# A change to a kernel

A Trainium2 kernel in raw Bass. Each change is traced through the code before it is run; then its result is given, and at the end why.

## The kernel

This version passes the check below. Parts that the changes do not touch are left out, as marked.

~~~python
from contextlib import ExitStack
import numpy as np
import concourse.bass as bass
from concourse import mybir
ALU = mybir.AluOpType
ACT = mybir.ActivationFunctionType
AX_X = mybir.AxisListType.X
F32 = mybir.dt.float32
F32R = mybir.dt.float32r
I32 = mybir.dt.int32
P = 128
NB, L, D = 8, 512, 128
NJ = L // P
NT = NB * NJ
# ... lines 15 to 19 left out
NE, EF = 16, 64
NG, EG = 4, NE // 4
TOPG, TOPK = 2, 4
NH = NT // 2
NPAIR = 6
NS = NE * EF // P + 1
FW = NS * P
QKV = 3 * D
QKVG = QKV + NE
# ... lines 29 to 32 left out
ROUTE_EPS = 1e-6
SCALE = HD ** -0.5
NSLOT = 2 * NJ
TH = NB // 2
NBIAS = QKV + 2 * D + QKVG
NROOT = 5 * NJ
NPART = (NS - 1) // 2
EXP_BITS = 0x7F800000
MARK = -2.0
NONE = -3.0
def build(nc, d, out):
    with ExitStack() as ctx:
        def sb(name, shape, dt=F32):
            return ctx.enter_context(nc.sbuf_tensor(name, shape, dt))
        early = ctx.enter_context(ExitStack())
        def sba(name, shape, dt=F32):
            return early.enter_context(nc.sbuf_tensor(name, shape, dt))
        def bank(name):
            return ctx.enter_context(nc.psum_tensor(name, [P, 512], F32))
        def sem(name):
            return ctx.enter_context(nc.semaphore(name))
        def bc(ap, axis, n):
            ap = ap.unsqueeze(axis)
            shape = list(ap.shape)
            shape[axis] = n
            return ap.to_broadcast(shape)
        def f32(ap):
            return ap.bitcast(F32)
        def after(eng, s, n):
            if isinstance(n, int) and n <= 0:
                return
            eng.wait_ge(s, n)
        x = sb("x", [P, NB, NJ, D])
        ident = sb("ident", [P, P])
        qkv2 = sb("qkv2", [P, NB, NJ, QKVG])
        xT_hi = sb("xT_hi", [P, NB, NJ, P], F32R)
        xT_lo = sb("xT_lo", [P, NB, NJ, P], F32R)
        w1_hi = sb("w1_hi", [P, FW], F32R)
        w1_lo = sb("w1_lo", [P, FW], F32R)
        w3_hi = sb("w3_hi", [P, FW], F32R)
        w3_lo = sb("w3_lo", [P, FW], F32R)
# ... lines 74 to 79 stand in the diff
        rope_a = sba("rope_a", [P, NJ, 2 * D])
        rope_b = sba("rope_b", [P, NJ, 2 * D])
        xn = sba("xn", [P, 2, NJ, D])
        xnT = sba("xnT", [P, NJ, P])
        mxy = sba("mxy", [P, NJ, D])
        mxm = sba("mxm", [P, NJ, D])
        g_qk = sba("g_qk", [P, 2, D])
        g_out = sba("g_out", [P, D])
        headmask = sba("headmask", [P, D + H])
        wout = sba("wout", [P, D])
        wd = sba("wd", [P, D])
        wdT = sba("wdT", [P, D])
        wmx_s = sba("wmx_s", [P, 2, NBLK])
        ones_raw = sba("ones_raw", [P, P])
        ones2 = sba("ones2", [P, P], F32R)
        wmx, b_raw, b_hi = (qkv2[:, b].rearrange("p j f -> p (j f)") for b in range(NB - 3, NB))
        b_raw, b_hi = (t[0:2, 0:NBIAS] for t in (b_raw, b_hi))
        b_sel = sba("b_sel", [2, 2])
        bias2 = sba("bias2", [P, NBIAS], F32R)
        bias_qkv = bias2[:, 0:QKV]
        bias_out = bias2[:, QKV:QKV + D]
        bias_ffn = bias2[:, QKV + D:QKV + 2 * D]
        bias_l1 = bias2[:, QKV + 2 * D:NBIAS]
        A2 = sba("A2", [RANK, 2, D])
        B2 = sba("B2", [RANK, 2, D])
        dir2 = sba("dir2", [P, 2, D])
        mag2 = sba("mag2", [P, 2])
        vu_sq = sba("vu_sq", [P, 2, D])
        vu_ss = sba("vu_ss", [P, 2])
        vu_n = sba("vu_n", [P, 4, 2])
        w_l1 = sba("w_l1", [P, QKVG])
        wl1_hi = sba("wl1_hi", [P, QKVG], F32R)
        wl1_lo = sba("wl1_lo", [P, QKVG], F32R)
        bst = sba("bst", [P, 2, NJ, 6])
        mv = sba("mv", [P, 2, NJ, 2])
        root = sba("root", [P, 5, NROOT])
        shift = sba("shift", [P, 2, NJ])
        ss = sba("ss", [P, NROOT - 2 * NJ])
        sq_dump = sba("sq_dump", [P, NJ, D])
# ... lines 119 to 140 left out
        table = nc.dram_tensor("comb_table", (NE, 2, NJ, TH, P), F32).ap()
# ... lines 142 to 186 left out
        rms_value = sem("rms_value")
        rooted = sem("rooted")
        rsqrt_step = sem("rsqrt_step")
        LNV, RSQ = 2, 5
        xn_ready = sem("xn_ready")
        xnT_ps = sem("xnT_ps")
        xnT_ready = sem("xnT_ready")
        mx_scale = sem("mx_scale")
        mx_y = sem("mx_y")
        mx_m = sem("mx_m")
        mx_q = sem("mx_q")
        xd_ready = sem("xd_ready")
        xdT_ps = sem("xdT_ps")
        xdT_ready = sem("xdT_ready")
        qkv_ps = sem("qkv_ps")
        qkv_act = sem("qkv_act")
        qkv_rope = sem("qkv_rope")
        rope_sum = sem("rope_sum")
        feat_ready = sem("feat_ready")
        qfT_ps = sem("qfT_ps")
        qfT_ready = sem("qfT_ready")
        vk_ps = sem("vk_ps")
        vk_ready = sem("vk_ready")
        num_ps = sem("num_ps")
        den_step = sem("den_step")
        attn_ready = sem("attn_ready")
        attnT_ps = sem("attnT_ps")
        attnT_ready = sem("attnT_ready")
        out_ps = sem("out_ps")
        out_sq = sem("out_sq")
        ffn_ps = sem("ffn_ps")
        proj_scaled = sem("proj_scaled")
        l0_ready = sem("l0_ready")
        x1_ready = sem("x1_ready")
        xn2_ready = sem("xn2_ready")
        xn2T_ps = sem("xn2T_ps")
        xn2T_hi = sem("xn2T_hi")
        xn2T_lo = sem("xn2T_lo")
# ... lines 225 to 233 stand in the diff
        top = sb("top", [P, NH, 8])
        chosen = sb("chosen", [P, NH, NE])
        wsel = sb("wsel", [P, NH, NE + 1])
        wsum = sb("wsum", [P, 2, NH])
        comb = sb("comb", [P, NT, NE])
        combT = sb("combT", [P, 2, 2, P])
        cw = sb("cw", [P, NPART, 2, TH * P])
        prod_qk = sb("prod_qk", [P, 2, NB, D])
        prod_pv = sb("prod_pv", [P, 2, D, NB])
        psum_p = sb("psum_p", [P, 2, TH, H])
        att = sb("att", [P, TH, D])
        attT = sb("attT", [P, TH, P])
        fin = sb("fin", [P, 2, TH, D])
        sg = sb("sg", [P, 512])
        sgc = sb("sgc", [P, 2, 512])
        hid = sb("hid", [P, 3, 512])
        scr = sb("scr", [P, 2, TH, H, NB])
# ... lines 251 to 256 stand in the diff
        combT_ready = sem("combT_ready")
        g_ps = sem("g_ps")
        u_ps = sem("u_ps")
        sg_ready = sem("sg_ready")
        sgc_ready = sem("sgc_ready")
        hid_ready = sem("hid_ready")
        y_ps = sem("y_ps")
        x_biased = sem("x_biased")
        qk_prod = sem("qk_prod")
        qk_red = sem("qk_red")
        s_max = sem("s_max")
        s_sub = sem("s_sub")
        p_ready = sem("p_ready")
        pv_prod = sem("pv_prod")
        pv_red = sem("pv_red")
        p_sum = sem("p_sum")
        att_ready = sem("att_ready")
        attT_ps = sem("attT_ps")
        attT_ready = sem("attT_ready")
        yback_ps = sem("yback_ps")
        fin_ready = sem("fin_ready")
        fin_free = sem("fin_free")
        stored = sem("stored")
        STEPS = NB + 4
        DEPTH = 5
        def chunk(i, k):
            c = i - k
            return c if not isinstance(i, int) or 0 <= c < NB else None
        def run(i, k, part):
            c = chunk(i, k)
            if c is not None:
                part(c)
        LAST_L1 = NB - 3
        def run_next(i, k, part):
            c = chunk(i, k)
            if c is not None and not (isinstance(c, int) and c >= LAST_L1):
                part(c)
        def run_end(i, k, part):
# ... lines 295 to 301 left out
        def pipeline(eng, step, last_step=None):
            for i in range(STEPS - 1):
                step(i)
            (last_step or step)(STEPS - 1)
        def at(i, n):
            return isinstance(i, int) and i == n
        def after_first(i):
            return not isinstance(i, int) or i > 0
        def before_last(i):
            return not isinstance(i, int) or i < STEPS - 1
        def upto(c):
            return min(c, NB) if isinstance(c, int) else c
# ... lines 314 to 322 left out
        END = NSLOT - 1
# ... lines 324 to 328 left out
        sc_bank = Q2[:, 0:NH * NE].rearrange("p (t e) -> p t e", e=NE)
# ... lines 330 to 345 left out
        def _(sp):
# ... lines 347 to 365 left out
            sp.dma_start(x[:, 2:NB], xv[:, 2:NB]).then_inc(ld_x[2], 16)
# ... lines 367 to 380 left out
            def keep_comb(half):
                sp.wait_ge(combT_ready, half + 1)
                settle(sp)
                for k in range(1 if half == 0 else 2):
                    for b in range(2):
                        sp.dma_start(table[:, half, :, 2 * k + b, :].rearrange("e j p -> j e p"),
                                     combT[NJ * NE * b:NJ * NE * (b + 1), half, k, :]).then_inc(comb_kept, 16)
# ... lines 388 to 393 left out
            def spread(n, q):
# ... lines 395 to 398 left out
                for r in range(2):
                    j, half = place(n)
                    src = table[4 * q + r:4 * q + r + 3:2, half, j].rearrange("s b p -> s (b p)")
# ... lines 402 to 414 left out
            def store(n):
                sp.wait_ge(fin_ready, n + 1)
                settle(sp)
                j, half = place(n)
                sp.dma_start(ov[:, TH * half:TH * half + TH, j, :], fin[:, n % 2]).then_inc(stored, 16)
# ... lines 420 to 431 left out
            j, half = place(END)
            for h in range(2):
                sp.wait_ge(fin_ready, END + 1 + h)
                settle(sp)
                ts = slice(TH // 2 * h, TH // 2 * (h + 1))
                sp.dma_start(ov[:, TH * half + TH // 2 * h:TH * half + TH // 2 * (h + 1), j, :], fin[:, END % 2, ts])\
                    .then_inc(stored, 16)
            sp.wait_ge(stored, 16 * (NSLOT + 1))
        def exp_of(act):
            def run(n):
                act.wait_ge(s_sub, n + 1)
                after(act, pv_prod, TH * n)
                after(act, p_sum, 2 * n)
                act.activation(prob[:, :, :, :], scr[:, n % 2], ACT.Exp, scale=SCALE).then_inc(p_ready, 1)
            return run
        @block.scalar
        def _(act):
# ... lines 449 to 453 left out
            act.activation(vu_n[:, 0, :], ones_raw[:, 0:2], ACT.Sqrt)
# ... lines 455 to 469 left out
            def vu_norm():
                act.wait_ge(vu_norm_ps, 1)
                act.activation(vu_n[:, 0, :], T1[:, 0:2], ACT.Sqrt).then_inc(vu_root, 1)
# ... lines 473 to 475 left out
            def weights_of_step(i):
                if at(i, 2):
                    vu_squares()
                if at(i, 4):
                    high_part(wl1_hi[:, :], w_l1[:, :], wl1_scaled, 1, wl1_hi_ready)
                if at(i, 2):
                    high_part(w1_hi[:, :], wraw[:, :], ld_w1, 32, w1_hi_ready)
                if at(i, 3):
# ... lines 484 to 492 left out
            def xn2_tiles(half):
                return lambda c: normalise_tiles(xn2, x[:, c], 1, (2 * half, 2 * half + 1)).then_inc(xn2_ready, 1)
# ... lines 495 to 514 left out
                    act.activation(v_ext[:, j, 0:D], q[:, 2 * D:QKV], ACT.Copy).then_inc(qkv_act, 1)
                return part
            def out_squares(c):
                act.wait_ge(out_ps, c + 1)
                for j in range(NJ):
                    a = act.activation(sq_dump[:, j, :], ND0[:, j * D:(j + 1) * D], ACT.Square,
                                       accum_out=ss[:, 2 * NJ + j:2 * NJ + j + 1])
                a.then_inc(out_sq, 1)
            def l1_tile(j):
                def part(c):
                    evac(qkv2[:, c, j, :], l1_bank(c, j)[:, 0:QKVG], (l1_ps, NJ * c + j + 1), [], l1_kept)
                return part
            def sigmoid(h):
                act.wait_ge(l1_kept, NH * (h + 1))
                b = slice(TH * h, TH * h + TH)
                src = qkv2[:, b, :, QKV:QKVG].rearrange("p b j e -> p (b j) e")
                act.activation(sc[:, NH * h:NH * h + NH, :], src, ACT.Sigmoid).then_inc(r_sig, 1)
                if h == 1:
                    act.activation(sc_bank, src, ACT.Sigmoid).then_inc(r_sig, 1)
            def norms_rooted(i):
                act.wait_ge(ln_value, LNV * (i + 1))
                act.wait_ge(rms_value, i + 1)
                act.activation(root[:, 1, :], root[:, 0, :], ACT.Sqrt).then_inc(rooted, 1)
            def step(i):
                if i == 1:
                    xnT_evac(0)
                norms_rooted(i)
                if i == STEPS - 2:
                    for j in range(1, NJ):
                        l1_tile(j)(i - 5)
                if i == 3:
                    vu_norm()
                if i > 1:
                    run(i, 1, xnT_evac)
                run(i, 2, xdT_evac)
                weights_of_step(i)
                run_next(i, 5, l1_tile(2))
                act.wait_ge(rsqrt_step, RSQ * (i + 1))
                run(i, 4, xn2_tiles(0))
# ... lines 554 to 559 stand in the diff
                run(i, 1, qkv_tile(0))
                run(i, 1, qkv_tile(1))
# ... lines 562 to 573 stand in the diff
                run(i, 4, l1_tile(0))
                run(i, 2, out_squares)
                if i == STEPS - 3:
                    return
                run(i, 4, l1_tile(1))
                run_end(i, 4, l1_tile(2))
                run_end(i, 4, l1_tile(3))
                if at(i, 1):
                    evac(wdT[:, :], ND1[:, 0:P], (wdT_ps, 1), [], wdT_ready)
            def combT_evac(h):
                act.wait_ge(combT_ps, h + 1)
                act.activation(combT[:, h], comb_bank(h)[:, 0:2 * P].rearrange("p (k f) -> p k f", k=2), ACT.Copy)\
                    .then_inc(combT_ready, 1)
            def last_step(i):
                norms_rooted(i)
                l1_tile(0)(NB - 2)
                l1_tile(1)(NB - 2)
                act.wait_ge(rsqrt_step, RSQ * (i + 1))
                xn2_tiles(0)(NB - 1)
                xn2_tiles(1)(NB - 1)
                l1_tile(2)(NB - 2)
                l1_tile(3)(NB - 2)
                xn2T_hi_evac(NB - 1)
                combT_evac(0)
                act.activation(vu_n[:, 0, :], vu_n[:, 0, :], ACT.Sigmoid)
                for j in range(NJ):
                    l1_tile(j)(NB - 1)
            pipeline(act, step, last_step)
            sigmoid(1)
            exp_done = exp_of(act)
            def gate(n, s):
                act.wait_ge(g_ps, NS * n + s + 1)
                if s == 0:
                    after(act, hid_ready, NS * (n - 1) + 1)
                gated = gate_bank(n, s) if s > 0 else sg
                act.activation(gated[:, :], gate_bank(n, s)[:, :], ACT.Silu).then_inc(sg_ready, 1)
            def attT_evac(u):
                evac(attT[:, :, :], tiles(ND1), (attT_ps, u + 1), [(yback_ps, u)], attT_ready)
            act.wait_ge(ld_w2, 64)
# ... lines 613 to 624 left out
        def _(pool):
# ... lines 626 to 628 left out
            at = 0
            for name, w in (("bqkv", QKV), ("bout", D), ("bffn", D)):
                pool.dma_start(b_raw[:, at:at + w], d[name].partition_broadcast(2)).then_inc(ld_bias, 16)
                at += w
            pool.dma_start(b_raw[:, at:at + QKVG], d["bl1"].partition_broadcast(2)).then_inc(ld_bias, 16)
# ... lines 634 to 640 left out
                pool.wait_ge(wd_round, 2)
                pool.tensor_tensor(wb, m2.rearrange("p (g f) -> p g f", f=MXB), bc(wmx_s[:, 0, :], 2, MXB),
                                   ALU.mult).then_inc(wd_ready, 1)
            def mx_over_scale(c):
                pool.wait_ge(xn_ready, c + 1)
                pool.wait_ge(mx_scale, 3 * c + 3)
                pool.tensor_tensor(blocks(mxy), blocks(xn[:, c % 2]), bc(amax[:, 2, :], 2, MXB), ALU.mult)\
                    .then_inc(mx_y, 1)
            def mx_round(c):
                pool.wait_ge(mx_m, 2 * c + 2)
                pool.tensor_tensor(mxy[:, :, :], mxy[:, :, :], mxm[:, :, :], ALU.add).then_inc(mx_q, 1)
                pool.wait_ge(mx_q, 2 * c + 1)
                pool.tensor_tensor(mxy[:, :, :], mxy[:, :, :], mxm[:, :, :], ALU.subtract).then_inc(mx_q, 1)
                pool.wait_ge(mx_q, 2 * c + 2)
                after(pool, xdT_ps, c)
                pool.tensor_tensor(blocks(xd), blocks(mxy), bc(amax[:, 1, :], 2, MXB), ALU.mult)\
                    .then_inc(xd_ready, 1)
            def rope_add(c):
                after(pool, feat_ready, c)
                after(pool, qfT_ps, c)
                for h in range(2):
                    js = slice(2 * h, 2 * h + 2)
                    pool.wait_ge(qkv_rope, NJ * c + 2 * h + 2)
                    pool.tensor_tensor(rope_ab[:, js].rearrange("p j n f -> p j (n f)"), rope_a[:, js, :],
                                       rope_b[:, js, :], ALU.add).then_inc(rope_sum, 1)
            def residual(c):
                pool.wait_ge(l0_ready, c + 1)
                settle(pool)
                pool.tensor_tensor(x[:, c], x[:, c], l0_sum[:, :, :], ALU.add).then_inc(x1_ready, 1)
            def biased(c):
                if c == 0:
                    pool.wait_ge(ld_w2, 64)
                pool.wait_ge(xn2_ready, 2 * c + 2)
                pool.tensor_tensor(x[:, c], x[:, c], bc(bout2[:, :], 1, NJ), ALU.add).then_inc(x_biased, 1)
            def low_part(dst, src, hi, hi_ready, ready):
                pool.wait_ge(hi_ready, 1)
                pool.tensor_tensor(dst, src, f32(hi), ALU.subtract).then_inc(ready, 1)
            def step(i):
# ... lines 679 to 685 stand in the diff
                run(i, 3, residual)
                run(i, 1, mx_round)
                if i == 1:
                    weight_rounded()
                run(i, 1, rope_add)
            pipeline(pool, step)
            def product_qk(n, t, j, half):
                after(pool, qk_red, TH * n + t - 1)
                settle(pool)
                pool.tensor_tensor(prod_qk[:, t % 2], bc(qkv2[:, TH * half + t, j, 0:D], 1, NB),
                                   qkv2[:, :, j, D:2 * D], ALU.mult).then_inc(qk_prod, 1)
            def products_pv(n, j):
                pool.wait_ge(p_ready, n + 1)
                for t in range(TH):
                    u = TH * n + t
                    after(pool, pv_red, u - 1)
                    settle(pool)
                    pool.tensor_tensor(
                        prod_pv[:, t % 2].rearrange("p (h e) b -> p b h e", e=HD),
                        bc(prob[:, t].rearrange("p h b -> p b h"), 3, HD),
                        qkv2[:, :, j, 2 * D:QKV].rearrange("p b (h e) -> p b h e", e=HD),
                        ALU.mult).then_inc(pv_prod, 1)
            pool.wait_ge(combT_ready, 1)
            settle(pool)
# ... lines 710 to 720 stand in the diff
                heads = lambda a: a[:, :, :].rearrange("p t (h e) -> p t h e", e=HD)
                pool.tensor_tensor(heads(att), heads(att), bc(psum_p[:, 1], 3, HD), ALU.mult)\
                    .then_inc(att_ready, 1)
            def less_max(n):
                pool.wait_ge(s_max, n + 1)
                pool.tensor_tensor(scr[:, n % 2], scr[:, n % 2], bc(smax[:, :, :], 3, NB), ALU.subtract)\
                    .then_inc(s_sub, 1)
            def unit(n):
                def next_qk(t):
# ... lines 730 to 735 stand in the diff
                next_qk(2)
                next_qk(3)
                normalise(n)
            for n in range(NSLOT):
                unit(n)
        @block.tensor
        def _(pe):
            def transposes(bank_, src, n=NJ, rows=P, signal=None):
                for j in range(n):
                    t = pe.transpose(bank_[0:rows, j * P:(j + 1) * P], src(j), ident[:, :])
                t.then_inc(signal, 1)
            def mm(o, lhsT, rhs, start, stop):
                return pe.matmul(o, lhsT, rhs, start=start, stop=stop)
            pe.wait_ge(ld_const, 32)
            pe.wait_ge(ones_set, 2)
            def weights_l1():
                pe.wait_ge(wd_ready, 1)
                pe.transpose(ND1[:, 0:P], wd[:, :], ident[:, :]).then_inc(wdT_ps, 1)
                pe.wait_ge(ld_dora, 160)
                for n in range(2):
                    t = mm(ND0[:, n * D:(n + 1) * D], A2[:, n, :], B2[:, n, :], True, True)
                t.then_inc(vu_ps, 1)
            def vu_norm():
                pe.wait_ge(vu_sq_ready, 1)
                mm(T1[:, 0:2], ones_raw[:, :], vu_ss[:, :], True, True).then_inc(vu_norm_ps, 1)
            def xd_transposes(c):
                pe.wait_ge(xd_ready, c + 1)
                if at(c, 1):
                    pe.wait_ge(vu_root, 1)
                transposes(T1, lambda j: xd[:, j, :], signal=xdT_ps)
            def xn_transposes(c):
                pe.wait_ge(xn_ready, c + 1)
                after(pe, attnT_ready, c - 1)
                transposes(T0, lambda j: xn[:, c % 2, j, :], signal=xnT_ps)
            def qf_transposes(c):
                pe.wait_ge(rope_sum, 2 * c + 2)
                pe.wait_ge(xdT_ready, c + 1)
                transposes(T1, lambda j: rope_ab[:, j, 0, :], signal=qfT_ps)
# ... lines 774 to 827 left out
            def l1_tile(j):
                def part(c):
# ... lines 830 to 832 left out
                    if at(c, 0) and j == 0:
                        pe.wait_ge(wl1_ready, 1)
                    if isinstance(c, int) and c >= LAST_L1:
                        pe.wait_ge(l1_kept, max(NJ * c + j - 2, NJ * LAST_L1))
                        pe.wait_ge(qkv_act, NT)
# ... lines 838 to 844 left out
            def comb_transposes(h):
                pe.wait_ge(comb_ready, h + 1)
                transposes(comb_bank(h), lambda k: comb[:, NH * h + 2 * NJ * k:NH * h + 2 * NJ * (k + 1), :]
                           .rearrange("p t e -> p (t e)"), n=2, signal=combT_ps)
            def step(i):
# ... lines 850 to 862 left out
                if at(i, STEPS - 1):
# ... lines 864 to 870 left out
                if at(i, 1):
                    weights_l1()
                if at(i, 2):
                    vu_norm()
            pipeline(pe, step)
            pe.wait_ge(xn2T_lo, NB)
            pe.wait_ge(combT_ready, 1)
            pe.wait_ge(l1_kept, NT - 1)
# ... lines 879 to 882 left out
            def down(n, s):
# ... lines 884 to 888 left out
                for t in range(TH):
# ... lines 890 to 901 left out
            def attention_product(n):
                pe.wait_ge(attT_ready, n + 1)
                for t in range(TH):
                    o = slice(t * P, (t + 1) * P)
                    m = mm(YB[n % 2][:, o], attT[:, t, :], wout2[:, :], False, t == TH - 1)
                m.then_inc(yback_ps, 1)
            def gate(n, s):
                j, half = place(n)
                hi = xT_hi[:, TH * half:TH * half + TH, j, :]
                lo = xT_lo[:, TH * half:TH * half + TH, j, :]
                at = routed_slice(s) % NS
                w = slice(at * P, (at + 1) * P)
                if n == 0 and s == 2:
                    pe.wait_ge(l1_kept, NT)
# ... lines 916 to 925 left out
            def up(n, s):
                j, half = place(n)
                hi = xT_hi[:, TH * half:TH * half + TH, j, :]
                lo = xT_lo[:, TH * half:TH * half + TH, j, :]
                at = routed_slice(s) % NS
                w = slice(at * P, (at + 1) * P)
# ... lines 932 to 956 left out
        def _(dve):
# ... lines 958 to 983 left out
            def rsqrt(i):
                at = RSQ * i
                dve.wait_ge(rooted, i + 1)
                V.reciprocal(root[:, 2, :], root[:, 1, :]).then_inc(rsqrt_step, 1)
                dve.wait_ge(rsqrt_step, at + 1)
                V.tensor_tensor(root[:, 3, :], root[:, 2, :], root[:, 2, :], ALU.mult).then_inc(rsqrt_step, 1)
                dve.wait_ge(rsqrt_step, at + 2)
                V.scalar_tensor_tensor(root[:, 3, :], root[:, 3, :], -0.5, root[:, 0, :], ALU.mult, ALU.mult)\
                    .then_inc(rsqrt_step, 1)
                dve.wait_ge(rsqrt_step, at + 3)
                V.scalar_tensor_tensor(root[:, 4, :], root[:, 3, :], 1.5, root[:, 2, :], ALU.add, ALU.mult)\
                    .then_inc(rsqrt_step, 1)
                dve.wait_ge(rsqrt_step, at + 4)
# ... lines 997 to 1043 left out
            def vu_scaled(k):
                dve.wait_ge(vu_root, 1)
                V.tensor_scalar(vu_n[:, 1, :], vu_n[:, 0, :], 1e-8, None, ALU.add).then_inc(w_step, 1)
                dve.wait_ge(w_step, k + 1)
                V.reciprocal(vu_n[:, 2, :], vu_n[:, 1, :]).then_inc(w_step, 1)
                dve.wait_ge(w_step, k + 2)
                V.tensor_tensor(vu_n[:, 3, :], vu_n[:, 2, :], mag2[:, :], ALU.mult).then_inc(w_step, 1)
                dve.wait_ge(w_step, k + 3)
                for n in range(2):
                    w = w_l1[:, 2 * n * D:(2 * n + 1) * D]
                    t = V.tensor_scalar(w, w, vu_n[:, 3, n:n + 1], None, ALU.mult)
# ... lines 1055 to 1108 left out
            def attention(c):
                dve.wait_ge(num_ps, c + 1)
                V.scalar_tensor_tensor(den[:, 0], bc(qk_norms(1)[:, :, 0], 2, H), DEN_EPS, NUM[:, :, D:D + H],
                                       ALU.mult, ALU.add).then_inc(den_step, 1)
                dve.wait_ge(den_step, 2 * c + 1)
                V.reciprocal(den[:, 1], den[:, 0]).then_inc(den_step, 1)
                dve.wait_ge(den_step, 2 * c + 2)
                V.tensor_tensor(attn[:, :, :].rearrange("p j (h e) -> p j h e", e=HD),
                                NUM[:, :, 0:D].rearrange("p j (h e) -> p j h e", e=HD),
                                bc(den[:, 1], 3, HD), ALU.mult).then_inc(attn_ready, 1)
            def projection_scaled(c):
                if c == 0:
                    dve.wait_ge(ld_wout, 32)
                for j in range(NJ):
                    t = V.scalar_tensor_tensor(l0_sum[:, j, :], ND0[:, j * D:(j + 1) * D],
                                               root[:, 4, 4 * NJ + j:4 * NJ + j + 1], g_out[:, :],
                                               ALU.mult, ALU.mult)
                t.then_inc(proj_scaled, 1)
            def plus_ffn(c):
                dve.wait_ge(proj_scaled, c + 1)
                dve.wait_ge(ffn_ps, c + 1)
                V.tensor_tensor(l0_sum[:, :, :], l0_sum[:, :, :], tiles(ND1), ALU.add).then_inc(l0_ready, 1)
            def xn2T_lo_part(c):
                dve.wait_ge(xn2T_hi, c + 1)
                V.tensor_tensor(xT_lo[:, c], tiles(T1), f32(xT_hi[:, c]), ALU.subtract)\
                    .then_inc(xn2T_lo, 1)
            r_done = [0]
            def step_of(ins):
                ins.then_inc(r_step, 1)
                r_done[0] += 1
            def routed():
                dve.wait_ge(r_step, r_done[0])
            def by_group(a):
                return a.rearrange("p t (g e) -> p (t g) e", e=EG)
            def scores_of(h):
                return sc[:, NH * h:NH * h + NH, :]
            def route_pairs(h):
                dve.wait_ge(r_sig, h + 1)
                s4 = by_group(scores_of(h))
# ... lines 1148 to 1161 stand in the diff
                    if g > 0:
                        a = V.tensor_tensor(above[:, :, g, 0:g], gv[:, :, 0:g], own(g), ALU.is_ge)
                    if g < NG - 1:
                        a = V.tensor_tensor(above[:, :, g, g + 1:NG], gv[:, :, g + 1:NG], own(NG - 1 - g), ALU.is_gt)
                step_of(a)
            def route_limits(h):
                routed()
                step_of(V.tensor_reduce(rank[:, :], above[:, :, :, :].rearrange("p t g f -> p (t g) f"), AX_X, ALU.add))
            def route_masked(h):
                routed()
                if h == 1:
                    dve.wait_ge(r_sig, 3)
                scores = (scores_of(0), sc_bank)[h]
                step_of(V.scalar_tensor_tensor(by_group(masked[:, :, :]), bc(rank[:, :], 2, EG), -3.0,
                                               by_group(scores), ALU.mult, ALU.min))
            def route_top(h):
                routed()
                for t in range(NH):
                    m = V.max(top[:, t, :], masked[:, t, :])
                step_of(m)
                routed()
                step_of(V.memset(top[:, :, TOPK:8], NONE))
            def route_chosen(h, part, parts):
                if part == 0:
                    routed()
                for t in range(NH // parts * part, NH // parts * (part + 1)):
                    m = V.match_replace(chosen[:, t, :], top[:, t, :], masked[:, t, :], MARK)
                if part == parts - 1:
                    step_of(m)
            def route_weights(h):
                routed()
                step_of(V.scalar_tensor_tensor(wsel[:, :, 0:NE], chosen[:, :, :], MARK,
                                               sc[:, NH * h:NH * h + NH, :], ALU.is_equal, ALU.mult))
            def route_sums(h):
                routed()
                step_of(V.tensor_reduce(wsum[:, 0, :], wsel[:, :, :], AX_X, ALU.add))
            def route_parts(h):
                routed()
                step_of(V.reciprocal(wsum[:, 1, :], wsum[:, 0, :]))
            def route_comb(h):
                routed()
                V.tensor_tensor(comb[:, NH * h:NH * h + NH, :], wsel[:, :, 0:NE], bc(wsum[:, 1, :], 2, NE), ALU.mult)\
# ... lines 1204 to 1209 stand in the diff
                    rope_table(0)
                    bias_rows()
                run(i, 2, features)
                run(i, 3, projection_scaled)
                if at(i, 3):
                    vu_scaled(k_l0[0])
                run(i, 1, mx_scales)
# ... lines 1217 to 1230 stand in the diff
                run(i, 1, rope_tile(0))
                run(i, 1, rope_tile(1))
                run(i, 1, mx_magic)
                if i == 1:
                    weights_l0()
                run(i, 2, attention)
                run(i, 1, rope_tile(2))
                run(i, 1, rope_tile(3))
                run(i, 4, xn2T_lo_part)
                run(i, -1, stats(0, stats1_ready))
# ... lines 1241 to 1255 stand in the diff
                u = TH * n + t
                dve.wait_ge(qk_prod, u + 1)
                if t == 0:
                    after(dve, p_ready, n - 1)
                V.tensor_reduce(scr[:, n % 2, t].rearrange("p h b -> p b h"), prod_qk[:, t % 2].rearrange("p b (h e) -> p b h e", e=HD), AX_X,
                                ALU.add).then_inc(qk_red, 1)
            def row_max(n):
                dve.wait_ge(qk_red, TH * n + TH)
                V.tensor_reduce(smax[:, :, :], scr[:, n % 2], AX_X, ALU.max)\
                    .then_inc(s_max, 1)
            def values(n, t):
                u = TH * n + t
                dve.wait_ge(pv_prod, u + 1)
                if t == 0:
                    after(dve, attT_ps, n)
                V.tensor_reduce(att[:, t], prod_pv[:, t % 2], AX_X, ALU.add)\
                    .then_inc(pv_red, 1)
            def sum_of_p(n):
                dve.wait_ge(p_ready, n + 1)
                after(dve, att_ready, n)
                V.tensor_reduce(psum_p[:, 0], prob[:, :, :, :], AX_X, ALU.add)\
                    .then_inc(p_sum, 1)
            def over_sum(n):
                dve.wait_ge(p_sum, 2 * n + 1)
                V.reciprocal(psum_p[:, 1], psum_p[:, 0]).then_inc(p_sum, 1)
            pipeline(dve, step)
            UB = (T0, T1)
            def weighted(n, s, k):
                if s > 0:
                    r = routed_slice(s)
                    dve.wait_ge(sg_ready, NS * n + s + 1)
                    after(dve, hid_ready, NS * n + s - 1)
                    if n == 0 and r == 0:
                        dve.wait_ge(ld_cw_one, 32)
                    if r % 2 == (1 if n == 0 and r < 2 else 0):
                        dve.wait_ge(ld_cw[r // 2], 32 * (n + 1))
                    V.tensor_tensor(sgc[:, k, :], gate_bank(n, s)[:, :], cw[:, r // 2, r % 2, :], ALU.mult)\
                        .then_inc(sgc_ready, 1)
            def hidden(n, s, k):
                if s > 0:
                    dve.wait_ge(sgc_ready, (NS - 1) * n + s)
                else:
                    dve.wait_ge(sg_ready, NS * n + s + 1)
                dve.wait_ge(u_ps, NS * n + s + 1)
                after(dve, y_ps, NS * n + s - 2)
                src = sgc[:, k, :] if s > 0 else sg[:, :]
                V.tensor_tensor(hid[:, s % 3, :], UB[k][:, :], src, ALU.mult)\
                    .then_inc(hid_ready, 1)
# ... lines 1304 to 1310 stand in the diff
                    a, b = TH // parts * h, TH // parts * (h + 1)
                    V.tensor_tensor(fin[:, n % 2, a:b], x[:, TH * half + a:TH * half + b, j, :],
                                    tiles(YB[n % 2])[:, a:b], ALU.add).then_inc(fin_ready, 1)
            def attention_of(u, p):
                first = (-4, -3, -2, -1) if u == 0 else (-7, -6, -1, 0) if u == END else (-8, -7, -2, -1)
                if p in first:
                    scores(u, first.index(p))
                if p == 0:
                    row_max(u)
                if p == 2:
                    sum_of_p(u)
                if p == 3:
                    over_sum(u)
                if 3 <= p < 3 + TH:
                    values(u, p - 3)
                if p == (10 if u == END else 15 if u == END - 1 else 13):
                    residual(u)
            def route_second(k):
                if k in ROUTE_AT:
                    route_chosen(1, ROUTE_AT.index(k), len(ROUTE_AT))
                if k == 23:
                    route_weights(1)
                if k == 24:
                    route_sums(1)
                if k == 25:
                    route_parts(1)
                if k == 26:
                    assert r_done[0] == 2 * R_ROUTE
                    route_comb(1)
            route_pairs(1)
            route_groups(1)
            route_above(1)
            for k in range(LAST):
                n, s = divmod(k, NS)
                if k < NSLICE:
                    weighted(n, s, side(n, s))
                for u, p in units(k):
                    attention_of(u, p)
                route_second(k)
                if k < NSLICE:
                    hidden(n, s, side(n, s))
                if k == 0:
                    route_limits(1)
                    route_masked(1)
                    assert r_done[0] == R_MASKED
                if k == 5:
                    route_top(1)
def constants():
# ... lines 1359 to 1366 left out
    sel = np.zeros((2 * NE, NS - 1, P), f)
    for r in range(2 * NE):
        e = r % NE
        sel[r, e * EF // P, (e * EF) % P:(e * EF) % P + EF] = 1.0
    tri = np.broadcast_to(np.tril(np.ones((NG, NG), f), -1), (P, NG, NG))
    return {"c_ident": np.eye(P, dtype=f), "c_headmask": hm, "c_headsel": hs, "c_cos": lay(cos), "c_sin": lay(sin),
            "c_sel": sel, "c_bsel": np.array([[1, 0], [-1, 1]], f), "c_tri": np.ascontiguousarray(tri)}
def kernel(**inputs):
# ... lines 1375 to 1378 left out
    arrays = {
# ... lines 1380 to 1388 left out
        "bl1": np.concatenate([a["L1_attn_bias_q"], a["L1_attn_k_b"], a["L1_attn_bias_v"],
                               np.zeros(NE, a["L1_attn_k_b"].dtype)]),
        "wout2T": t(a["L1_attn_out_w"]), "bout2": a["L1_attn_out_b"],
        "w1T": t(a["L1_ffn_w1_e"].reshape(NE * EF, D)), "w1sT": t(a["L1_ffn_w1_s"]),
        "w3T": t(a["L1_ffn_w3_e"].reshape(NE * EF, D)), "w3sT": t(a["L1_ffn_w3_s"]),
        "w2T": np.ascontiguousarray(a["L1_ffn_w2_e"].transpose(0, 2, 1).reshape(NE * EF, D)),
# ... lines 1395 to 1400 left out
    out = nc.dram_tensor("out_x", (NB, L, D), F32, kind="ExternalOutput").ap()
# ... lines 1402 to 1404 left out
~~~

## The check

Each version is built for the chip and then run in the instruction-level simulator with its race detector on. The run must end, and the outputs must be finite and agree with the reference within bounds. A version can fail by a data race, a semaphore race, a deadlock, NaN or inf, wrong values, a read of memory that it has not written, or a refusal by the build. The simulator fills memory that was never written with NaN and refuses most reads of bytes that still belong to an earlier tile.

## Change 1, to the kernel above

~~~diff
--- before.py
+++ after.py
@@ -74,6 +74,9 @@
         w2 = sb("w2", [P, NS, D])
         wout2 = sb("wout2", [P, D])
         bout2 = sb("bout2", [P, D])
+        gs = sb("gs", [P, NH * NG])
+        pairs = sb("pairs", [P, NH * NG, NPAIR])
+        sc = sb("sc", [P, NT, NE])
         rope_c = sba("rope_c", [P, NJ, 2, D])
         rope_s = sba("rope_s", [P, NJ, 2, D])
         wqkv = sba("wqkv", [P, QKV])
@@ -225,9 +228,6 @@
         l1_ps = sem("l1_ps")
         l1_kept = sem("l1_kept")
         early.close()
-        sc = sb("sc", [P, NT, NE])
-        pairs = sb("pairs", [P, NH * NG, NPAIR])
-        gs = sb("gs", [P, NH * NG])
         above = sb("above", [P, NH, NG, NG])
         rank = sb("rank", [P, NH * NG])
         masked = sb("masked", [P, NH, NE])
@@ -251,6 +251,7 @@
         smax = sb("smax", [P, TH, H])
         prob = sb("prob", [P, TH, H, NB])
         r_sig = sem("r_sig")
+        r_cleared = sem("r_cleared")
         r_step = sem("r_step")
         comb_ready = sem("comb_ready")
         combT_ps = sem("combT_ps")
@@ -554,6 +555,8 @@
                 run(i, 4, xn2_tiles(1))
                 run_next(i, 5, l1_tile(3))
                 run(i, 2, qfT_evac)
+                if at(i, STEPS - 4):
+                    sigmoid(0)
                 if i == 0:
                     xn_tiles(0)
                     bias_high()
@@ -562,12 +565,10 @@
                 if i > 0:
                     run(i, 0, xn_tiles)
                 run(i, 4, xn2T_hi_evac)
-                if at(i, STEPS - 3):
-                    sigmoid(0)
+                if at(i, STEPS - 4):
+                    act.activation(vu_n[:, 0, :], vu_n[:, 0, :], ACT.Sqrt)
                 run(i, 1, qkv_tile(2))
                 run(i, 2, attnT_evac)
-                if at(i, STEPS - 3):
-                    act.activation(vu_n[:, 0, :], vu_n[:, 0, :], ACT.Sqrt)
                 if i == STEPS - 2:
                     return
                 run(i, 1, qkv_tile(3))
@@ -679,7 +680,6 @@
                 if i == 4:
                     pool.wait_ge(rsqrt_step, RSQ * (i + 1))
                     low_part(w3_lo[:, :], w3raw[:, :], w3_hi[:, :], w3_hi_ready, w3_ready)
-                run(i, 5, biased)
                 run(i, 1, mx_over_scale)
                 if i == 2:
                     low_part(w1_lo[:, :], wraw[:, :], w1_hi[:, :], w1_hi_ready, w1_ready)
@@ -710,11 +710,12 @@
             for b in range(2):
                 pool.dma_start(table[:, 0, :, 2 + b, :].rearrange("e j p -> j e p"),
                                combT[NJ * NE * b:NJ * NE * (b + 1), 0, 1, :]).then_inc(comb_kept_pool, 16)
+            biased(0)
+            biased(1)
             pool.wait_ge(l1_kept, NT)
             pool.wait_ge(r_step, R_ABOVE)
             for t in range(TH):
                 product_qk(0, t, 0, 0)
-            biased(NB - 1)
             def normalise(n):
                 pool.wait_ge(p_sum, 2 * n + 2)
                 pool.wait_ge(pv_red, TH * n + TH)
@@ -730,6 +731,8 @@
                     if n + 1 < NSLOT:
                         product_qk(n + 1, t, *place(n + 1))
                 next_qk(0)
+                if n + 2 < NB:
+                    biased(n + 2)
                 less_max(n)
                 next_qk(1)
                 products_pv(n, n % NJ)
@@ -1148,14 +1151,16 @@
                 V.tensor_tensor(pairs[:, :, 0:3], s4[:, :, 0:3], s4[:, :, 1:4], ALU.add)
                 V.tensor_tensor(pairs[:, :, 3:5], s4[:, :, 0:2], s4[:, :, 2:4], ALU.add)
                 step_of(V.tensor_tensor(pairs[:, :, 5:6], s4[:, :, 0:1], s4[:, :, 3:4], ALU.add))
+            def route_cleared():
+                V.memset(wsel[:, :, NE:NE + 1], ROUTE_EPS)
+                V.memset(above[:, :, :, :], 0.5 - TOPG).then_inc(r_cleared, 1)
             def route_groups(h):
                 routed()
-                if h == 0:
-                    V.memset(above[:, :, :, :], 0.5 - TOPG)
-                    V.memset(wsel[:, :, NE:NE + 1], ROUTE_EPS)
                 step_of(V.tensor_reduce(gs[:, :], pairs[:, :, :], AX_X, ALU.max))
             def route_above(h):
                 routed()
+                if h == 0:
+                    dve.wait_ge(r_cleared, 1)
                 gv = gs[:, :].rearrange("p (t g) -> p t g", g=NG)
                 for g in range(NG):
                     own = lambda n: gv[:, :, g:g + 1].to_broadcast([P, NH, n])
@@ -1204,6 +1209,8 @@
                     .then_inc(comb_ready, 1)
             def step(i):
                 run(i, 1, mx_maxima)
+                if at(i, STEPS - 3):
+                    route_cleared()
                 rsqrt(i)
                 if i == 0:
                     rope_table(1)
@@ -1217,14 +1224,16 @@
                 if at(i, 4):
                     dve.wait_ge(wl1_scaled, 1)
                     low_part(wl1_lo[:, :], w_l1[:, :], wl1_hi[:, :], wl1_hi_ready, wl1_ready)
+                if at(i, STEPS - 3):
+                    route_above(0)
                 run(i, 2, head_blocks)
                 run(i, 3, plus_ffn)
+                if at(i, STEPS - 3):
+                    route_limits(0)
+                    route_masked(0)
                 if at(i, STEPS - 2):
-                    route_masked(0)
-                    route_top(0)
+                    route_chosen(0, 1, 2)
                 if at(i, STEPS - 1):
-                    route_chosen(0, 1, 2)
-                    route_weights(0)
                     route_sums(0)
                     route_parts(0)
                     route_comb(0)
@@ -1241,15 +1250,16 @@
                 run(i, 3, stats(1, stats2_ready))
                 if before_last(i):
                     ln_values(i)
-                if at(i, STEPS - 3):
+                if at(i, STEPS - 4):
                     route_pairs(0)
                     route_groups(0)
-                    route_above(0)
-                    route_limits(0)
+                if at(i, STEPS - 3):
+                    route_top(0)
+                    route_chosen(0, 0, 2)
                 if before_last(i):
                     rms_values(i)
                 if at(i, STEPS - 2):
-                    route_chosen(0, 0, 2)
+                    route_weights(0)
                 if at(i, 1):
                     vu_sum()
             def scores(n, t):
@@ -1304,7 +1314,7 @@
             def residual(n):
                 j, half = place(n)
                 dve.wait_ge(yback_ps, n + 1)
-                dve.wait_ge(x_biased, NB)
+                dve.wait_ge(x_biased, TH * half + TH)
                 dve.wait_ge(fin_free, n + 1)
                 parts = 2 if n == END else 1
                 for h in range(parts):
~~~

### Trace

1. Diff, in order.
 - `gs`, `pairs`, `sc` move from after `early.close()` to before the `sba` tensors, so nothing early shares their bytes and later tensors shift.
 - New semaphore `r_cleared`.
 - Act: `sigmoid(0)` goes from step 9 (STEPS-3; STEPS=12) to step 8, and the `vu_n` Sqrt to step 8.
 - Pool: `biased` leaves the pipeline. Calls 0 and 1 follow it; 2..7 sit in units 0..5.
 - DVE: memsets of `wsel` and `above` move to `route_cleared` at step 9. Routing stages of half 0 start at step 8.
 - DVE `residual` waits `x_biased` for `TH * half + TH` instead of NB.

2. Sizes. NB=8, NJ=4, NT=32, NH=16, NE=16, TH=4. `sc` is 2048 B per partition, `pairs` 1536 and `gs` 256, together 3840. Persistent tensors before them sum to 124928, so the base becomes 128768. Late tensors come to about 69.3 KB (with H=16), about 198.1 KB in all, under about 208 KiB. Printed early tensors come to about 48.7 KB, but lines 119 to 140 hold more, so that total cannot be formed. The growth there is 3840 B; a small space risk stays open.

3. Does Act have 16 kept tiles when `sigmoid(0)` waits at step 8? Chunk c's tiles 0 and 1 are kept at step c+4, and tiles 2 and 3 by `run_next(i, 5, ...)` at step c+5. Chunk 3 (< LAST_L1 = 5) gets tiles 2 and 3 at step 8, both before the inserted call. `act.wait_ge(l1_kept, NH * (h + 1))` needs 16 and gets exactly 16. It reads chunks 0..3 of `qkv2`, all kept.

4. Can the DVE wait in `route_pairs(0)`, now at step 8, close a cycle? It waits `r_sig` 1. Before the sigmoid, Act step 8 waits `ln_value` 18, `rms_value` 9, `rsqrt_step` 45, and PE evacuations. `rms_value` 9 comes from DVE step 7 and `rsqrt_step` 45 from early step 8. What DVE withholds while stalled is only `rms_values(8)`, whose consumer is `norms_rooted(9)`. Anything later on DVE passes through `rsqrt(9)`, which itself needs Act step 9, so nothing in Act step 8 could have needed it in the working version. `ln_values(8)` stands ahead of the stall. No cycle.

5. `sc`, `pairs`, `gs` at step 8: rope tables are still in use then (chunk 7 runs `rope_tile` at step 8). If these aliased `rope_c`, Act's sigmoid would race with DVE. They now lie ahead of `rope_c = sba(...)`, so the overlap is gone.

6. New overlays, offsets from `rope_c`: `above` 0–1024, `rank` to 1280, `masked` to 2304, `top` to 2816, `chosen` to 3840, `wsel` 3840–4928, `wsum` to 5056, `comb` to 7104, `combT` to 9152, `cw` to 25536, `prod_qk` to 33728, `prod_pv` to 41920. `rope_c` is 0–4096, `rope_s` to 8192, `wqkv` to 9728.
 - `above` and `wsel` are set at the top of step 9. `run(9, 1, rope_tile)` is chunk 8, so none; the last rope read was on DVE itself in step 8. The Trainium skill calls the VectorE queue strict FIFO, so the wait of `routed()` in `route_groups(0)` at step 8, on `r_step` from a DVE instruction after that read, covers it. The printed lines show no other reader of the tables.
 - `combT` now covers `wqkv`. Act writes it after `combT_ps`, which PE posts after all qkv matmuls; matmuls finish in program order.
 - `cw` covers `rope_a`, `rope_b`, `xn`, `mxy`. Its DMA waits are partly left out, but it reads a table fed from `combT`, downstream of chunk 7's attention.
 - `prod_qk` covers `g_out`, `wout`, `ones2` and the start of `bias2`. Pool waits `l1_kept` 32 and `R_ABOVE`, after the last bias matmul and `projection_scaled(7)`.
 - `vu_n` (about 41112) lies under `prod_pv`, first written after `p_ready`, which Act posts after its last `vu_n` access.

7. Routing dependencies. Half 0 order: pairs, groups (step 8), above, limits, masked, top, chosen part 0 (step 9), chosen part 1, weights (step 10), sums, parts, comb (step 11). Each stage except chosen part 1 calls `routed()`; part 1 only continues from the same `top` and `masked`. The order of `step_of` calls is unchanged, so counts are still 11 per half and the asserts hold. Who fills the diagonal of `above` before `route_limits` reads it? `route_cleared`; `route_above` at h==0 adds `dve.wait_ge(r_cleared, 1)`. The increment rides on the second memset, after `wsel`'s on the same FIFO, so both are covered.

8. The `vu_n` Sqrt at step 8 takes the norm rooted at step 3, finite and nonnegative. Its result feeds only the later dummy Sigmoid; `vu_scaled` used the norm at DVE step 3.

9. `biased`. Removed waits go with the calls: `ld_w2` at c==0 is retained in `biased(0)`, and each call keeps `xn2_ready` 2c+2, so Act has finished reading `x[:, c]`. Calls run 0,1, then 2..7 in units 0..5, since `n + 2 < NB`. Each chunk is biased once, and in ascending order.

10. Does the looser `residual` wait cover the bytes read? `x[:, TH * half + a:TH * half + b, j, :]` reads chunks 0..3 for half 0 (wait 4) or 4..7 for half 1 (wait 8). Ascending order makes 4 mean chunks 0..3. Concurrent Pool writes to 4..7 touch other bytes. `x_biased` has one incrementing engine.

11. Does `residual(0)` wait on something Pool cannot reach? Count 4 needs `biased(3)` in Pool unit 1, behind `product_qk(2, 0)`, which needs `qk_red` 7, i.e. `scores(1, 2)`, and behind `normalise(0)`, needing `pv_red` 4 and `p_sum` 2. Those DVE steps are u=0 at p 3..6 and u=1 at p=-2. `units(k)` is left out; with the natural spacing of NS=9, u=0 p=13 is u=1 p=4, after them. `biased(3)` precedes `less_max(1)`, so it does not even need `row_max(1)`.

12. Half 1: `residual(4)` needs 8, `biased(7)` in unit 5, behind `product_qk(6, 0)` with `qk_red` 23, i.e. `scores(5, 2)`. At u=4 p=13 that has run. Later units find the count already 8. Neighbouring Pool products touch no `x`, so inserting `biased` between them adds no hazard.

13. Weighing: no certain fault is found. The riskiest new access is Act's `sc` write at step 8, closed by placing `sc` ahead of `rope_c`; next is `residual`'s reduced wait, closed by ascending `biased` and `TH * half + TH`. Left over are the unseen early sizes and `units(k)`. The forecast is that it passes.

Verdict before the run: it passes the check (chance of passing: 88 in 100).

### Result

The version passed the check. It also gave the right result on a Trainium2 chip.

## Why change 1 passed

A near version failed with a data race:

~~~text
RaceCondition: Single-core race (core 0)
READ(rope_c) without proper synchronization with prior op WRITE(sc) which is Activation instruction #231, but this READ is only synchronized with Activation instructions through #224.
Prior Instruction I-631 : ACT Activation wait:S[l1_kept]>=16 out=[dt.float32@sc_set:[[512, 128], [1, 256]]] in=[dt.float32@qkv2_set+384:[[12800, 128], [400, 16], [1, 16]], 0, 1, 0] func=ActivationFunctionType.Sigmoid  update:S[r_sig]++1
Current Instruction I-3753 : DVE TensorTensor wait:S[qkv_ps]>=29 out=[dt.float32@rope_a_set:[[1024, 128], [1, 256]]] in=[dt.float32@Q0_set:[[512, 128], [1, 256]], dt.float32@rope_c_set:[[1024, 128], [1, 256]]] op=AluOpType.mult 
~~~

From that version to this one:

~~~diff
--- before.py
+++ after.py
@@ -75,4 +75,7 @@
         wout2 = sb("wout2", [P, D])
         bout2 = sb("bout2", [P, D])
+        gs = sb("gs", [P, NH * NG])
+        pairs = sb("pairs", [P, NH * NG, NPAIR])
+        sc = sb("sc", [P, NT, NE])
         rope_c = sba("rope_c", [P, NJ, 2, D])
         rope_s = sba("rope_s", [P, NJ, 2, D])
@@ -226,7 +229,4 @@
         l1_kept = sem("l1_kept")
         early.close()
-        sc = sb("sc", [P, NT, NE])
-        pairs = sb("pairs", [P, NH * NG, NPAIR])
-        gs = sb("gs", [P, NH * NG])
         above = sb("above", [P, NH, NG, NG])
         rank = sb("rank", [P, NH * NG])
@@ -252,4 +252,5 @@
         prob = sb("prob", [P, TH, H, NB])
         r_sig = sem("r_sig")
+        r_cleared = sem("r_cleared")
         r_step = sem("r_step")
         comb_ready = sem("comb_ready")
@@ -1151,12 +1152,14 @@
                 V.tensor_tensor(pairs[:, :, 3:5], s4[:, :, 0:2], s4[:, :, 2:4], ALU.add)
                 step_of(V.tensor_tensor(pairs[:, :, 5:6], s4[:, :, 0:1], s4[:, :, 3:4], ALU.add))
+            def route_cleared():
+                V.memset(wsel[:, :, NE:NE + 1], ROUTE_EPS)
+                V.memset(above[:, :, :, :], 0.5 - TOPG).then_inc(r_cleared, 1)
             def route_groups(h):
                 routed()
-                if h == 0:
-                    V.memset(above[:, :, :, :], 0.5 - TOPG)
-                    V.memset(wsel[:, :, NE:NE + 1], ROUTE_EPS)
                 step_of(V.tensor_reduce(gs[:, :], pairs[:, :, :], AX_X, ALU.max))
             def route_above(h):
                 routed()
+                if h == 0:
+                    dve.wait_ge(r_cleared, 1)
                 gv = gs[:, :].rearrange("p (t g) -> p t g", g=NG)
                 for g in range(NG):
@@ -1207,4 +1210,6 @@
             def step(i):
                 run(i, 1, mx_maxima)
+                if at(i, STEPS - 3):
+                    route_cleared()
                 rsqrt(i)
                 if i == 0:
~~~

The place that could most easily have broken is Act's early write to `sc`. `sigmoid(0)` now runs at step 8, while DVE still runs `rope_tile` for chunk 7.

In the near version, `sc` was the first tensor after `early.close()`, so it took the bytes of `rope_c`. The message names the pair: Act's Sigmoid I-631 (`l1_kept` >= 16) writes 256 floats of `sc`, and DVE's multiply I-3753 reads 256 floats of `rope_c`. Its wait on `qkv_ps` is 29 = 4 * 7 + 1, the first tile of chunk 7. DVE waits for `r_sig` only later in that step, in `route_pairs(0)`, and was synchronized with Act only through #224, not #231.

`sc = sb("sc", [P, NT, NE])` now stands before `rope_c = sba(...)`, with `pairs` and `gs` beside it, so no early tensor shares their bytes. Before the change, `sigmoid(0)` ran at step 9, when `run(i, 1, rope_tile(0))` has no chunk.

`above` now starts the reused region, but `route_cleared()` writes it on DVE at step 9, after the last printed rope read.

The deciding rule comes from the message: a read and another engine's write to the same bytes must be ordered by synchronization. The printed allocations locate the overlap.

The trace in hindsight. The forecast was right, and step 5 decided it: it named the race of Act's sigmoid with the rope tables and the move that removes it. Step 7 is false in "Each stage except chosen part 1 calls `routed()`": `route_pairs` does not call it either; it waits on `r_sig`. Step 6 gave `combT` as covering `wqkv`; at 7104–9152 it covers 1088 B of `rope_s` and 960 B of `wqkv`.

Step 2 left the early total open because of left-out lines; the build now settles that it fits. Steps 10 to 12 relied on unprinted `place` and `units(k)`; the pass settles that this run neither hangs nor races there.

To carry over. When a write is moved earlier, find whose bytes its buffer reuses and whether another engine still reads them at the new time; here the buffer left the region freed by `early.close()`.
